# A change to a kernel

A Trainium2 kernel in raw Bass. Each change is traced through the code before it is run; then its result is given, and at the end why.

## The inputs

The reference program's inputs, by name, type and shape:

~~~text
x: float32 [2, 512, 128]
ctx_1024: float32 [2, 154, 128]
mask_BxS2_bk0: bool [2, 154]
mask_BxS_ik0: int32 [2, 512]
L0_xattn_Wq: float32 [32, 128]
L0_xattn_bq: float32 [32]
L0_xattn_Wk: float32 [32, 128]
L0_xattn_bk: float32 [32]
L0_xattn_Wo: float32 [128, 1024]
L0_xattn_bo: float32 [128]
L0_ffn_ln1_w: float32 [128]
L0_ffn_ln1_b: float32 [128]
L0_ffn_ln2_w: float32 [128]
L0_ffn_ln2_b: float32 [128]
L0_ffn_conv_w: float32 [128, 1, 3]
L0_ffn_attn_w: float32 [128, 384]
L0_ffn_proj_w: float32 [128, 128]
L0_ffn_router_w: float32 [128, 4]
L0_ffn_expert_wv: float32 [4, 128, 1024]
L0_ffn_expert_proj: float32 [4, 512, 128]
L1_xattn_Wq: float32 [128, 1024]
L1_xattn_Wkv: float32 [128, 2048]
L1_xattn_Wout: float32 [1024, 128]
L1_xattn_bout: float32 [128]
L1_ffn_Win: float32 [128, 64]
L1_ffn_bin_: float32 [64]
L1_ffn_W1: float32 [64, 16]
L1_ffn_b1: float32 [64, 16]
L1_ffn_W2: float32 [64, 16]
L1_ffn_b2: float32 [64]
L1_ffn_Wout: float32 [64, 128]
L1_ffn_bout: float32 [128]
~~~

## The kernel

This version passes the check below. Parts that the changes do not touch are left out, as marked.

~~~python
from contextlib import ExitStack
import numpy as np
import concourse.bass as bass
from concourse import mybir
F32 = mybir.dt.float32
BF16 = mybir.dt.bfloat16
I32 = mybir.dt.int32
U8 = mybir.dt.uint8
ALU = mybir.AluOpType
ACT = mybir.ActivationFunctionType
AX = mybir.AxisListType
P = 128
B, T, D = 2, 512, 128
QT = T // P
NT = B * QT
KEYS = 154
KM, KR = 128, 26
KPAD = 160
HA, HDA = 8, 4
HB, HDB = 16, 8
HC, HDC = 16, 64
GH = 8
BANK_HEADS = ((0, 3), (3, 6), (6, 8))
UW = GH * KEYS
BLK = GH + GH // 4
E, FF = 4, 512
FC = FF // P
SLOTS = QT + E - 1
NS = B * SLOTS
NEG = -1.0e30
EPS = 1.0e-5
MASK_NEG = 1.0e6
M1 = 64
ROWS = 96
SPLIT = 9 * HDB
SHIFT = SPLIT + 3
HG = 4
(V_LN1W, V_LN1B, V_LN2W, V_LN2B, V_CONV, V_W1, V_B1, V_W2, V_BIN, V_B2, V_BQ, V_BK, V_HM) = (
    0, 1, 2, 3, 4, 7, 15, 23, 31, 32, 33, 34, 35)
V_N = 43
R_BO, R_BOUT1, R_BOUT2, R_RANK, R_N = 0, 1, 2, 3, 4
class Own:
    def __init__(self, eng, sem):
        self.eng, self.sem, self.n = eng, sem, 0
    def __call__(self, ins):
        ins.then_inc(self.sem, 1)
        self.n += 1
    def wait(self):
        self.eng.wait_ge(self.sem, self.n)
class Carve:
    def __init__(self, tensor):
        self.t, self.at = tensor, 0
    def f32(self, cols, rows=P):
        a = self.t[0:rows, self.at:self.at + cols]
        self.at += cols
        return a
    def bf16(self, cols, rows=P):
        return self.f32(cols // 2, rows).bitcast(BF16)
def program(nc, t_in, out):
    ctx = ExitStack()
    with ctx:
        def sb(name, shape, dt=F32):
            return ctx.enter_context(nc.sbuf_tensor(name, shape, dt))
        def sem(name):
            return ctx.enter_context(nc.semaphore(name))
        X = sb("X", [P, NT, D])
        U = sb("U", [P, NT, D])
        XN = sb("XN", [P, NT, D])
        XT = sb("XT", [P, B, T])
        HT = sb("HT", [P, B, T + 2])
# ... lines 71 to 115 left out
        WW = sb("WW", [P, GH, D])
# ... lines 117 to 137 left out
        BIGW = 22000
# ... lines 139 to 141 left out
        PN = [c.f32(BLK * P) for _ in range(2)]
        PT = [c.f32(BLK * P).rearrange("p (n q) -> p n q", n=BLK) for _ in range(2)]
# ... lines 144 to 148 left out
        KTA = c.f32(B * KEYS, HA * HDA).rearrange("p (b k) -> p b k", b=B)
# ... lines 150 to 179 left out
        G = c.f32(2 * FF).rearrange("p (r f) -> p r f", r=2)
        GT = c.f32(2 * FC * P).rearrange("p (r f t) -> p r f t", r=2, f=FC)
        YS = c.f32(B * SLOTS * D).rearrange("p (b s d) -> p b s d", b=B, s=SLOTS)
        assert c.at <= 2 * HB * T
        c.at = 2 * HB * T + 8 * T
        XS = c.f32(SLOTS * D).rearrange("p (s d) -> p s d", s=SLOTS)
        assert c.at <= BIGW, c.at
        XST = [HC2[:].rearrange("p b t -> p (b t)"), HT[:].rearrange("p b t -> p (b t)")]
# ... lines 188 to 190 left out
        RJ = c.f32(GH * B * T).rearrange("p (j t) -> p j t", j=GH)
        inner = c.f32(2 * B * T).rearrange("p (r t) -> p r t", r=2)
        assert c.at <= BIGW, c.at
        PS = ctx.enter_context(nc.psum_tensor("PS", [P, 8, 512], F32))
        scr_qk = nc.dram_tensor("scr_qk", (B, 2, SPLIT, HB, T), BF16, kind="Internal").ap()
        scr_x = [nc.dram_tensor(f"scr_x{b}", (SLOTS * P, D), F32, kind="Internal").ap() for b in range(B)]
        scr_y = [nc.dram_tensor(f"scr_y{b}", (SLOTS * P, D), F32, kind="Internal").ap() for b in range(B)]
        scr_m = nc.dram_tensor("scr_m", (B, 3, HB * QT * P), BF16, kind="Internal").ap()
        F_UNIT = (3, 6, 9)
        F_QKV = (14,30)
        F_LN = 26
        F_LATE = 32
        def prec_jobs():
            for c in range(HC // 2 + 1):
                if c < HC // 2:
                    yield "k", c, 2
                    yield "v", c, 1
                if c >= 1:
                    yield "kk", 2 * c - 2, 1
                    yield "kk", 2 * c - 1, 1
                if c >= 2 and c % 2 == 0:
                    for b in range(B):
                        yield "vw", (c // 2 - 1, b), 1
                        yield "vr", (c // 2 - 1, b), 1
        PREC = list(prec_jobs())
        def fold_bank(n):
            return n % 3 if n < F_LATE else 6 + n % 2
        for b in range(B):
            PREC.insert(F_QKV[b], ("xv", b, 1))
        N_PREC = sum(j[2] for j in PREC)
# ... lines 221 to 226 left out
        LNS = ("a", "u", "b", "m", "c", "d")
# ... lines 228 to 256 left out
        m_ready = [sem(f"m_ready{b}") for b in range(B)]
        st_mm, st_exp, av_step, yg_ready = sem("st_mm"), sem("st_exp"), sem("av_step"), sem("yg_ready")
        y_turned, y_norm, yT_mm, yT_ready, proj_mm, attn_added = (sem(n) for n in (
            "y_turned", "y_norm", "yT_mm", "yT_ready", "proj_mm", "attn_added"))
        logit_mm, routed = sem("logit_mm"), sem("routed")
        chosen_ready, rank_mm, placed = sem("chosen_ready"), sem("rank_mm"), sem("placed")
        slots_zeroed = sem("slots_zeroed")
        scattered = [sem(f"scattered{b}") for b in range(B)]
        slots_loaded = [sem(f"slots_loaded{b}") for b in range(B)]
        slots_stored = [sem(f"slots_stored{b}") for b in range(B)]
        gathered = [sem(f"gathered{b}") for b in range(B)]
        slot_turned, slot_T = sem("slot_turned"), sem("slot_T")
        hid_mm, gate_ready, g_ready, g_turned, gT_ready, moe_mm, y_ready, moe_added = (sem(n) for n in (
            "hid_mm", "gate_ready", "g_ready", "g_turned", "gT_ready", "moe_mm", "y_ready", "moe_added"))
        cb_mm, cb_ready, b2_ready, inner_ready, ww_ready = (sem(n) for n in (
            "cb_mm", "cb_ready", "b2_ready", "inner_ready", "ww_ready"))
        s_in_mm, s_in_ready, relu_ready, ffn_mm, ffn_added = (sem(n) for n in (
            "s_in_mm", "s_in_ready", "relu_ready", "ffn_mm", "ffn_added"))
        stored = sem("stored")
        own_dve = sem("own_dve")
        UNITS = {"A": NT, "C": 2 * NT}
        PER = {"A": 1, "C": 2}
        LN_BANK = 7
        R_AT, R_COLS = 64, (QT + 1) * E
        Z_EARLY, Z_WOUT, Z_SLOT, Z_ALL = 8, 9, 11, 18 + SLOTS
        PARTS = ((0, QT), (QT, NT - 1), (NT - 1, NT))
        S_BANK = (7, 1, 0)
        PIECES = (((0, 2), 2), ((2, 4), 3), ((7, 8), 6), ((4, 6), 4), ((6, 7), 5))
        PART_PIECES = ((0, 1), (3, 4), (2,))
        LAST = 2
        J_JOIN = GH - 2
        J_FIRST = 2
        J_EARLY1 = 4
        J_EARLY = 6
        J_SUM = 6
        Y_BANK = (4, 5, 6, 4)
        M_TURN = 32 + 2
        M_MERGE = 32+10
        S_MAX = (64 - M_MERGE) // 2
        S_TAIL = 17
        S_LN = 21
        S_RANK = 24
        SLOT_PARTS = ((0, QT), (QT, SLOTS))
        N_YT, N_PROJ, N_LNM, N_LOGIT, N_RANK, N_LNC = 0, 1, 3, 3, 4, SLOTS + 4
        U_LNC, U_LND = 7, 2 * QT + 6
        PREA = ([("kk", 0, k) for k in range(3)] + [("vw", 0, k) for k in range(2)] + [("kk", 1, k) for k in range(3)]
                + [("vr", 0, 0)] + [("vw", 1, k) for k in range(2)] + [("vr", 1, 0)])
        def max_parts(m):
            if m < M_MERGE:
                return [((0, 1), 2 * (m % 3), s_mm, s_max, m + 1)]
            k = 2 * (m - M_MERGE)
            return [((j,), 5 + (k + j) % 3, s1_mm, s1_max, k + j + 1) for j in range(2)]
        def av_bank(b, g):
            return 4 + g % 2 if b else 4
        ident = cst[:, 0, :]
        identb, mask_qk, mask_kq = cstb[:, 0, :], cstb[:, 1, :], cstb[:, 2, :]
        block = ctx.enter_context(nc.Block())
        @block.sync
        def _(sp):
# ... lines 316 to 342 left out
            for b in range(B):
                sp.dma_start(scr_x[b].rearrange("(s p) d -> p s d", p=P),
                             zrow[:].unsqueeze(1).to_broadcast([P, SLOTS, D])).then_inc(slots_zeroed, 16)
            for j in range(2):
                sp.dma_start(win2[:, 64 * j:64 * j + 64], i["D_Win"]).then_inc(ld_d, 16)
# ... lines 348 to 374 left out
            for b in range(B):
                sp.wait_ge(scattered[b], 16 * QT)
                if b:
                    sp.wait_ge(slot_turned, len(SLOT_PARTS) * b)
                sp.dma_start(XS, scr_x[b].rearrange("(s p) d -> p s d", p=P)).then_inc(slots_loaded[b], 16)
            for b in range(B):
                sp.wait_ge(y_ready, SLOTS * (b + 1))
                sp.dma_start(scr_y[b].rearrange("(s p) d -> p s d", p=P), YS[:, b]).then_inc(slots_stored[b], 16)
            for k, ((lo, hi), _) in enumerate(PIECES):
                sp.wait_ge(ffn_added, k + 1)
                sp.dma_start(out.rearrange("b (t p) d -> p (b t) d", p=P)[:, lo:hi, :], X[:, lo:hi, :]).then_inc(stored, 16)
            sp.wait_ge(stored, 16 * len(PIECES))
        @block.gpsimd
        def _(pool):
# ... lines 389 to 397 left out
            def ln_rsqrt(name, seqs=range(B), tiles=None):
                for b in seqs:
                    pool.wait_ge(ln_var[name], b + 1)
                    s = slice(*(tiles or (b * QT, b * QT + QT)))
                    pool.tensor_tensor(rstd[:, s], ve[:, s], minus_half[:, s], ALU.pow).then_inc(ln_rstd[name], 1)
# ... lines 403 to 419 left out
            pool.iota(fullk[:], [[0, E], [P, QT]], base=0, channel_multiplier=0, allow_small_or_imprecise_dtypes=True).then_inc(zeroed, 1)
            pool.iota(slotk[:], [[1, SLOTS], [0, E - 1]], base=0, channel_multiplier=0, allow_small_or_imprecise_dtypes=True).then_inc(zeroed, 1)
            for s in range(SLOTS):
                pool.memset(slotw[:, s, :], float(E ** s)).then_inc(zeroed, 1)
            for r, base in enumerate((0, -1)):
# ... lines 425 to 428 left out
            pool.memset(kz, 0.0).then_inc(zeroed, 1)
            unit_norms("A", {NT - 1: lambda: ln_rsqrt("u", (0,))})
            ln_rsqrt("b", (0,))
            ln_rsqrt("u", (1,))
# ... lines 433 to 452 left out
            def scatter(b):
                pool.wait_ge(placed, b + 1)
                pool.wait_ge(slots_zeroed, 16 * B)
                for t in range(QT):
                    pool.indirect_dma_start(scr_x[b], bass.IndirectOffsetOnAxis(ap=pos[:, b, t:t + 1], axis=0),
                                            XN[:, QT * b + t, :], None).then_inc(scattered[b], 16)
            def gather(b):
                pool.wait_ge(slots_stored[b], 16)
                for t in range(QT):
                    pool.indirect_dma_start(XN[:, QT * b + t, :], None, scr_y[b],
                                            bass.IndirectOffsetOnAxis(ap=pos[:, b, t:t + 1], axis=0)).then_inc(gathered[b], 16)
            ln_rsqrt("m", (0,))
            scatter(0)
            ln_rsqrt("m", (1,))
            scatter(1)
            gather(0)
            ln_rsqrt("c", (0,))
            pool.wait_ge(ln_rstd["c"], 1)
            pool.wait_ge(hid_mm, NS)
            pool.memset(PN[0][:, GH * P:BLK * P], 0.0).then_inc(zeroedC, 1)
            def second_blocks():
                pool.wait_ge(unit_norm["C"], 2)
                pool.wait_ge(moe_mm, NS)
                pool.memset(PN[1][:, GH * P:BLK * P], 0.0).then_inc(zeroedC, 1)
                pool.wait_ge(zeroedC, 2)
            pool.wait_ge(zeroedC, 1)
            unit_norms("C", {1: second_blocks, 3: lambda: gather(1), 5: lambda: ln_rsqrt("c", (1,)), 2 * QT + 3: lambda: ln_rsqrt("d", (0,))})
            for part in range(1, len(PARTS)):
                ln_rsqrt("d", (part,), PARTS[part])
        @block.vector
        def _(dve):
            own = Own(dve, own_dve)
            tile = lambda n: slice(n, n + 1)
            def ln_stats(name, src, b, ready, tiles=None):
                ready()
                lo, hi = tiles or (b * QT, b * QT + QT)
                for n in range(lo, hi):
                    own(dve.bn_stats(stats[:, n, :], src[:, n, :]))
                own.wait()
                for n in range(lo, hi):
                    own(dve.bn_aggr(mv[:, n, :], stats[:, n, :]))
                own.wait()
                s = slice(lo, hi)
                dve.tensor_scalar(ve[:, s], mv[:, s, 1], EPS, None, ALU.add).then_inc(ln_var[name], 1)
            def ln_apply(name, src, dst, b, tiles=None):
                dve.wait_ge(ln_rstd[name], b + 1)
                for n in range(*(tiles or (b * QT, b * QT + QT))):
                    dve.tensor_scalar(dst[:, n, :], src[:, n, :], mv[:, n, 0:1], rstd[:, tile(n)],
                                      ALU.subtract, ALU.mult).then_inc(ln_norm[name], 1)
# ... lines 502 to 531 left out
            def add_tile(st, n):
                dve.wait_ge(tile_mm[st], n + 1)
                dve.tensor_tensor(X[:, n, :], PS[:, 6, 0:D], X[:, n, :], ALU.add).then_inc(tile_added[st], 1)
            for b in range(B):
                ln_stats("a", X, b, lambda: dve.wait_ge(ld_x[b], 16))
            dve.wait_ge(ld_vec, 16)
            dve.tensor_scalar(bqA, vec[0:32, V_HM:V_HM + HA], vec[0:32, V_BQ:V_BQ + 1], None, ALU.mult).then_inc(bqA_ready, 1)
# ... lines 539 to 543 left out
            def keys_by_head(b):
                dve.tensor_tensor(KzA[0:HA * HDA, b], KTA[:, b:b + 1, :].to_broadcast([32, HA, KEYS]),
                                  vec[0:32, V_HM:V_HM + HA].unsqueeze(2).to_broadcast([32, HA, KEYS]),
                                  ALU.mult).then_inc(kzA_ready, 1)
# ... lines 548 to 562 left out
            def x_plus(b, row):
                s = slice(QT * b, QT * b + QT)
                own(dve.tensor_tensor(X[:, s, :], X[:, s, :], row.unsqueeze(1).to_broadcast([P, QT, D]), ALU.add))
                own.wait()
            def constants():
                dve.wait_ge(ld_rows, 32)
                for b in range(B):
                    x_plus(b, rowv[:, R_BO, :])
                dve.tensor_scalar(beforeb[:], cst[:, 1, :], 0.0, None, ALU.is_lt).then_inc(consts_ready, 1)
                dve.tensor_copy(cstb[:], cst[:]).then_inc(consts_ready, 1)
                own(dve.tensor_copy(rowbias[:], maskx[:]))
                own.wait()
                own(dve.tensor_scalar(rowbias[:], rowbias[:], -1.0, 1.0, ALU.mult, ALU.add))
                own.wait()
                own(dve.tensor_scalar(rowbias[:], rowbias[:], -MASK_NEG, None, ALU.mult))
# ... lines 578 to 581 left out
            def ln_u_stats(b):
                ln_stats("u", X, b, lambda: dve.wait_ge(tile_added["A"], QT * b + QT))
            def ln_b_stats(b):
                ln_apply("u", X, U, b)
                ln_stats("b", U, b, lambda: dve.wait_ge(ln_norm["u"], QT * b + QT))
            def convolve(b):
                dve.wait_ge(ln_T["b"], b + 1)
                dve.wait_ge(zeroed, Z_ALL)
                h = HT[:, b, :]
                o = HC2[:, b, :]
                own(dve.tensor_scalar(o, h[:, 0:T], vec[:, V_CONV:V_CONV + 1], None, ALU.mult))
                own.wait()
                own(dve.scalar_tensor_tensor(o, h[:, 1:T + 1], vec[:, V_CONV + 1:V_CONV + 2], o, ALU.mult, ALU.add))
                own.wait()
                dve.scalar_tensor_tensor(o, h[:, 2:T + 2], vec[:, V_CONV + 2:V_CONV + 3], o,
                                         ALU.mult, ALU.add).then_inc(conv_ready, 1)
            def rotate(b):
                dve.wait_ge(ld_b, 64)
                for s in range(2):
                    dve.wait_ge(qkv_mm, 4 * b + 2 * s + 2)
                    own(dve.tensor_tensor(qk[:, s], PS[:, 3 + 2 * s, :], cossin[:, 0], ALU.mult))
                    own(dve.tensor_tensor(tsin[:, s], PS[:, 4 + 2 * s, :], cossin[:, 1], ALU.mult))
                own.wait()
                dve.tensor_tensor(qk, qk, tsin, ALU.add).then_inc(qk_ready, 1)
            def split_first():
                dve.wait_ge(qk_ready, 1)
                dve.tensor_copy(P3[:, :, 0, :], qk).then_inc(part_ready[0], 1)
                dve.wait_ge(part_ready[0], 1)
                own(dve.tensor_tensor(qk, qk, P3[:, :, 0, :], ALU.subtract))
                own.wait()
                dve.tensor_copy(P3[:, :, 1, :], qk).then_inc(part_ready[0], 1)
                dve.wait_ge(part_ready[0], 2)
                dve.tensor_tensor(P3[:, :, 2, :], qk, P3[:, :, 1, :], ALU.subtract).then_inc(part_ready[0], 1)
# ... lines 615 to 627 left out
            def split_maxima(b):
                dve.wait_ge(m_turned, b + 1)
                mt = PS[0:HB * QT, 6, 0:P]
                own(dve.tensor_scalar(nmf[:, 0], mt, -1.0, None, ALU.mult))
                own.wait()
                own(dve.tensor_copy(nm3[:, b, 0], nmf[:, 0]))
                own.wait()
                own(dve.tensor_tensor(nmf[:, 1], nmf[:, 0], nm3[:, b, 0], ALU.subtract))
                own.wait()
                own(dve.tensor_copy(nm3[:, b, 1], nmf[:, 1]))
                own.wait()
                dve.tensor_tensor(nm3[:, b, 2], nmf[:, 1], nm3[:, b, 1], ALU.subtract).then_inc(m_split, 1)
            def maximum(m):
                b, n = divmod(m, 32)
                hp, qt = divmod(n, QT)
                for heads, bank, mm_done, max_done, count in max_parts(m):
                    k = len(heads)
                    h = 2 * hp + heads[0]
                    dve.wait_ge(mm_done, count)
                    dve.tensor_reduce(mB[:, b, h:h + k, qt], PS[:, bank:bank + k, 0:(qt + 1) * P],
                                      AX.X, ALU.max).then_inc(max_done, 1)
            def copy_outputs(b, groups):
                for g in groups:
                    dve.wait_ge(av_step, QT * (4 * b + g + 1))
                    if b:
                        dve.wait_ge(y_turned, QT * b)
                    dve.tensor_copy(yg[:, g, :], PS[:, av_bank(b, g), :]).then_inc(yg_ready, 1)
            def normalise_outputs(b):
                for qt in range(QT):
                    n = QT * b + qt
                    dve.wait_ge(y_turned, n + 1)
                    yv = PS[:, Y_BANK[qt], :].rearrange("p (h m) -> p h m", h=HB)
                    own(dve.reciprocal(rB[:, n % 2, :].unsqueeze(2), yv[:, :, HDB:HDB + 1]))
                    own.wait()
                    if b:
                        dve.wait_ge(yT_mm, b)
                    dve.tensor_tensor(yn[:, qt].rearrange("p (h d) -> p h d", h=HB), yv[:, :, 0:HDB],
                                      rB[:, n % 2, :].unsqueeze(2).to_broadcast([P, HB, HDB]), ALU.mult).then_inc(y_norm, 1)
            def add_attention(b):
                dve.wait_ge(proj_mm, b + 1)
                s = slice(QT * b, QT * b + QT)
                dve.tensor_tensor(U[:, s, :], PS[:, 5, :].rearrange("p (t d) -> p t d", t=QT), U[:, s, :],
                                  ALU.add).then_inc(attn_added, 1)
            def x_plus_u(b):
                s = slice(QT * b, QT * b + QT)
                own(dve.tensor_tensor(X[:, s, :], X[:, s, :], U[:, s, :], ALU.add))
                own.wait()
            def route(b):
                s = slice(QT * b, QT * b + QT)
                dve.wait_ge(logit_mm, b + 1)
                L = PS[:, 6, b * QT * E:(b + 1) * QT * E].rearrange("p (n e) -> p n e", e=E)
                dve.tensor_copy(lg[:, 0, s], L).then_inc(routed, 1)
                dve.wait_ge(routed, b + 1)
                own(dve.tensor_reduce(mx[:, 0, s], lg[:, 0, s], AX.X, ALU.max))
                own.wait()
                own(dve.tensor_tensor(lg[:, 1, s], lg[:, 0, s], mx[:, 0, s].unsqueeze(2).to_broadcast([P, QT, E]), ALU.is_equal))
                own.wait()
                own(dve.tensor_tensor(lg[:, 2, s], lg[:, 1, s],
                                      rowv[:, R_RANK, 0:QT * E].rearrange("p (n e) -> p n e", e=E), ALU.mult))
                own.wait()
                own(dve.tensor_reduce(mx[:, 1, s], lg[:, 2, s], AX.X, ALU.max))
                own.wait()
                dve.wait_ge(zeroed, Z_ALL)
                dve.tensor_tensor(chosen[:, b, 0:QT], lg[:, 2, s], mx[:, 1, s].unsqueeze(2).to_broadcast([P, QT, E]),
                                  ALU.is_equal).then_inc(chosen_ready, 1)
            def place_rows(b):
                dve.wait_ge(rank_mm, b + 1)
                R = PS[:, 6, R_AT + b * R_COLS:R_AT + (b + 1) * R_COLS].rearrange("p (t e) -> p t e", e=E)
                own(dve.tensor_tensor(over[:], R[:, QT, :].unsqueeze(2).to_broadcast([P, E, QT]), fullk[:], ALU.is_gt))
                own.wait()
                own(dve.scalar_tensor_tensor(sums[:], lower[:], 0.0, over[:].rearrange("p e k -> p (e k)").unsqueeze(1).to_broadcast([P, 2 * E, E * QT]),
                                             ALU.is_lt, ALU.mult))
                own.wait()
                own(dve.tensor_reduce(place[:], sums[:], AX.X, ALU.add))
                own.wait()
                own(dve.scalar_tensor_tensor(rank[:, 0], place[:, 0:E].unsqueeze(1).to_broadcast([P, QT, E]), float(P), R[:, 0:QT, :],
                                             ALU.mult, ALU.add))
                own(dve.tensor_tensor(past[:], place[:, E:2 * E - 1].unsqueeze(1).to_broadcast([P, SLOTS, E - 1]),
                                      slotk[:], ALU.is_le))
                own.wait()
                own(dve.tensor_tensor(rank[:, 1], rank[:, 0], chosen[:, b, 0:QT], ALU.mult))
                own(dve.tensor_tensor(past[:], past[:], slotw[:], ALU.mult))
                own.wait()
                own(dve.tensor_reduce(posf[:], rank[:, 1], AX.X, ALU.add))
                own(dve.tensor_reduce(slot_ef[:], past[:].rearrange("p s e -> p (s e)"), AX.X, ALU.add))
                own.wait()
                own(dve.tensor_copy(slot_e[:, b], slot_ef[:]))
                dve.tensor_copy(pos[:, b], posf[:]).then_inc(placed, 1)
            def fold_last():
                dve.wait_ge(ld_d, 64)
                for j in range(GH):
                    dve.tensor_scalar(WW[:, j, :], wout2[:], vec[:, V_W2 + j:V_W2 + j + 1], None, ALU.mult).then_inc(ww_ready, 1)
                dve.tensor_scalar(b2r[:], ones[0:M1, :], vec[0:M1, V_B2:V_B2 + 1], None, ALU.mult).then_inc(b2_ready, 1)
                dve.wait_ge(cb_mm, 1)
                dve.tensor_tensor(cbias[:], PS[:, LN_BANK, 0:D], rowv[:, R_BOUT2, :], ALU.add).then_inc(cb_ready, 1)
            def ln_m(b):
                ln_stats("m", U, b, lambda: dve.wait_ge(attn_added, b + 1))
                x_plus_u(b)
                dve.wait_ge(v_ready, B)
                ln_apply("m", U, XN, b)
            def gates(n):
                dve.wait_ge(gate_ready, n + 1)
                if n >= 2:
                    dve.wait_ge(g_turned, n - 1)
                dve.tensor_tensor(G[:, n % 2], sg[:, n % 2], PS[:, 2 * (n % 2) + 1, :], ALU.mult).then_inc(g_ready, 1)
            def keep_slot(n):
                b, i = divmod(n, SLOTS)
                dve.wait_ge(moe_mm, n + 1)
                dve.tensor_copy(YS[:, b, i], PS[:, 5, 0:D]).then_inc(y_ready, 1)
            def add_experts(b):
                dve.wait_ge(gathered[b], 16 * QT)
                s = slice(QT * b, QT * b + QT)
                dve.tensor_tensor(X[:, s, :], X[:, s, :], XN[:, s, :], ALU.add).then_inc(moe_added, 1)
            for m in range(M_TURN):
                maximum(m)
# ... lines 743 to 750 left out
                    copy_outputs(0, (step // QT - 1,))
            split_maxima(1)
            copy_outputs(0, range(S_MAX // QT, 4))
            normalise_outputs(0)
            add_attention(0)
            ln_m(0)
            copy_outputs(1, (0,))
            fold_last()
            route(0)
            place_rows(0)
            copy_outputs(1, (1, 2, 3))
            normalise_outputs(1)
            for n in range(NS):
                gates(n)
                if n >= 2:
                    keep_slot(n - 2)
                if n == N_PROJ:
                    add_attention(1)
                    ln_stats("m", U, 1, lambda: dve.wait_ge(attn_added, 2))
                    x_plus_u(1)
                    ln_apply("m", U, XN, 1)
                elif n == N_LOGIT:
                    route(1)
                elif n == N_RANK:
                    place_rows(1)
                elif n == N_LNC:
                    add_experts(0)
                    ln_stats("c", X, 0, lambda: dve.wait_ge(moe_added, 1))
                    ln_apply("c", X, XN, 0)
                    dve.wait_ge(ln_norm["c"], QT)
                    x_plus(0, rowv[:, R_BOUT1, :])
            def ln_c_stats():
                add_experts(1)
                ln_stats("c", X, 1, lambda: dve.wait_ge(moe_added, B))
            def ln_c_second():
                ln_apply("c", X, XN, 1)
                dve.wait_ge(ln_norm["c"], NT)
                x_plus(1, rowv[:, R_BOUT1, :])
            def ln_d_first():
                ln_apply("d", X, XN, 0)
                dve.wait_ge(ln_norm["d"], QT)
                dve.wait_ge(cb_ready, 1)
                x_plus(0, cbias[:])
            units("C", lambda u: rowbias[:, tile(u // 2)], {
                0: lambda: keep_slot(NS - 2),
                1: lambda: keep_slot(NS - 1),
                4: ln_c_stats,
                5: ln_c_second,
                2 * QT + 3: lambda: ln_stats("d", X, 0, lambda: dve.wait_ge(tile_added["C"], QT)),
                2 * QT + 5: ln_d_first})
            def sum_inner(b, js):
                def part(i):
                    i.then_inc(inner_ready, 1)
# ... lines 804 to 817 left out
            def add_last(b):
                for k in PART_PIECES[b]:
                    (lo, hi), bank = PIECES[k]
                    dve.wait_ge(ffn_mm, k + 1)
                    dve.tensor_tensor(X[:, lo:hi, :], PS[:, bank, 0:(hi - lo) * D].rearrange("p (t d) -> p t d", d=D),
                                      X[:, lo:hi, :], ALU.add).then_inc(ffn_added, 1)
            add_tile("C", NT - 2)
            ln_stats("d", X, 1, lambda: dve.wait_ge(tile_added["C"], NT - 1), PARTS[1])
            sum_inner(0, range(1))
            ln_apply("d", X, XN, 1, PARTS[1])
            sum_inner(0, range(1, J_SUM))
            add_tile("C", NT - 1)
            ln_stats("d", X, 2, lambda: dve.wait_ge(tile_added["C"], NT), PARTS[2])
            ln_apply("d", X, XN, 2, PARTS[2])
            sum_inner(0, range(J_SUM, GH))
# ... lines 833 to 840 left out
        def _(act):
            def copy(dst, src, scale=1.0):
                return act.activation(dst, src, ACT.Copy, scale=scale)
            def ln_out(name, dst, w=None, bias=None, seqs=range(B)):
                for b in seqs:
                    act.wait_ge(ln_turned[name], b + 1)
                    if w is None:
                        copy(dst[:, b, :], PS[:, LN_BANK, :]).then_inc(ln_T[name], 1)
                    else:
                        act.activation(dst[:, b, :], PS[:, LN_BANK, :], ACT.Identity,
                                       scale=w, bias=bias).then_inc(ln_T[name], 1)
# ... lines 852 to 868 left out
            def copy_A(m0, m1):
                for m in range(m0, m1):
                    kind, b, k = PREA[m]
                    bank = 3 + m % 3
                    act.wait_ge(preA_mm, 1 + m + 1)
                    if kind == "kk":
                        h0, h1 = BANK_HEADS[k]
                        copy(kkA[:, b, h0 * KEYS:h1 * KEYS], PS[:, bank, 0:(h1 - h0) * KEYS], 0.5).then_inc(preA_act, 1)
                    elif kind == "vw":
                        copy(vwAm[:, b, 512 * k:512 * k + 512], PS[:, bank, :]).then_inc(preA_act, 1)
                    else:
                        copy(vwAr[:, b].rearrange("p g o -> p (g o)"), PS[:, bank, 0:2 * D]).then_inc(preA_act, 1)
# ... lines 881 to 911 left out
            ln_out("a", XT, seqs=(1,))
            units("A", {0: lambda: copy_A(7, 10), 1: lambda: copy_A(10, len(PREA)), NT: lambda: copy_C(0, F_UNIT[0]),
                        NT + 1: lambda: copy_C(F_UNIT[0], F_UNIT[1])})
            ln1 = (vec[:, V_LN1W:V_LN1W + 1], vec[:, V_LN1B:V_LN1B + 1])
            ln_out("b", HT[:, :, 2:T + 2], *ln1, seqs=(0,))
            copy_C(F_UNIT[1], F_LN)
            ln_out("b", HT[:, :, 2:T + 2], *ln1, seqs=(1,))
            copy_C(F_LN, len(PREC))
            act.wait_ge(scr_written[B - 1], 16 * 6)
            def turn_outputs(b):
                act.wait_ge(yT_mm, b + 1)
                copy(yT[:].rearrange("p t q -> p (t q)"), PS[:, LN_BANK, :]).then_inc(yT_ready, 1)
            ln2 = (vec[:, V_LN2W:V_LN2W + 1], vec[:, V_LN2B:V_LN2B + 1])
            def slots_out(b, part):
                lo, hi = SLOT_PARTS[part]
                act.wait_ge(slot_turned, len(SLOT_PARTS) * b + part + 1)
                act.activation(XST[b][:, lo * P:hi * P], PS[:, LN_BANK, 0:(hi - lo) * P], ACT.Identity,
                               scale=ln2[0], bias=ln2[1]).then_inc(slot_T, 1)
            def copy_gates(n):
                act.wait_ge(g_turned, n + 1)
                if n >= 2:
                    act.wait_ge(moe_mm, n - 1)
                copy(GT[:, n % 2].rearrange("p f t -> p (f t)"), PS[:, 4, :]).then_inc(gT_ready, 1)
            for n in range(B * 4 * QT * 2):
                s, pair = divmod(n, 2)
                w = T - P * (s % QT)
                act.wait_ge(st_mm, n + 1)
                if s >= 2:
                    act.wait_ge(av_step, s - 1)
                slot = 4 * (s % 2) + 2 * pair
                act.activation(PTb[:, slot:slot + 2, 0:w], PS[:, 2 * pair:2 * pair + 2, 0:w], ACT.Exp,
                               scale=float(HDB) ** -0.5).then_inc(st_exp, 1)
                if n == 2 * S_TAIL + 1:
                    turn_outputs(0)
                if n == 2 * S_LN + 1:
                    ln_out("m", XT, *ln2, seqs=(0,))
            for part in range(len(SLOT_PARTS)):
                slots_out(0, part)
            for n in range(NS):
                act.wait_ge(hid_mm, n + 1)
                if n >= 2:
                    act.wait_ge(g_ready, n - 1)
                act.activation(sg[:, n % 2], PS[:, 2 * (n % 2), :], ACT.Silu).then_inc(gate_ready, 1)
                if n == N_YT:
                    turn_outputs(1)
                elif n == N_LNM:
                    ln_out("m", XT, *ln2, seqs=(1,))
                if n >= 1:
                    copy_gates(n - 1)
                if n == SLOTS - 1:
                    for part in range(len(SLOT_PARTS)):
                        slots_out(1, part)
                elif n == N_LNC + 1:
                    ln_out("c", XT, seqs=(0,))
            copy_gates(NS - 1)
            def ln_d_out(b):
                lo, hi = PARTS[b]
                act.wait_ge(ln_turned["d"], b + 1)
                copy(XT[:].rearrange("p b t -> p (b t)")[:, lo * P:hi * P], PS[:, LN_BANK, 0:(hi - lo) * P]).then_inc(ln_T["d"], 1)
            def inner_input(b):
                lo, hi = PARTS[b]
                act.wait_ge(s_in_mm, b + 1)
                act.activation(sT[:, lo * P:hi * P], PS[:, S_BANK[b], 0:(hi - lo) * P], ACT.Identity,
                               bias=vec[:, V_BIN:V_BIN + 1]).then_inc(s_in_ready, 1)
                act.wait_ge(s_in_ready, b + 1)
            def inner_units(b, js):
                c = slice(PARTS[b][0] * P, PARTS[b][1] * P)
                for j in js:
                    act.activation(RJ[:, j, c], sT[:, c], ACT.Relu, scale=vec[:, V_W1 + j:V_W1 + j + 1],
                                   bias=vec[:, V_B1 + j:V_B1 + j + 1]).then_inc(relu_ready, 1)
            def first_inner():
                inner_input(0)
                inner_units(0, range(J_FIRST))
            units("C", {U_LNC: lambda: ln_out("c", XT, seqs=(1,)), U_LND: lambda: ln_d_out(0),
                        2 * NT - 1: first_inner, 2 * NT: lambda: inner_units(0, range(J_FIRST, J_EARLY))})
            ln_d_out(1)
            inner_input(1)
# ... lines 989 to 995 left out
        def _(pe):
            def mm(o, lhsT, rhs, start=True, stop=True):
                return pe.matmul(o, lhsT, rhs, start=start, stop=stop)
            def turn(name, src, seqs=range(B)):
                for b in seqs:
                    pe.wait_ge(ln_norm[name], QT * b + QT)
                    if b:
                        pe.wait_ge(ln_T[name], b)
                    for t in range(QT):
                        i = pe.transpose(PS[:, LN_BANK, t * P:t * P + P], src[:, QT * b + t, :], ident)
                    i.then_inc(ln_turned[name], 1)
            def units(st, kk, vwm, vwr, between={}):
                n_u, per = UNITS[st], PER[st]
                for u in range(n_u + 3):
                    if u < n_u:
                        n, hg = divmod(u, per)
                        b, t = divmod(n, QT)
                        if t == 0 and hg == 0:
# ... lines 1014 to 1041 left out
                    if 2 <= u <= n_u + 1:
# ... lines 1043 to 1046 left out
                        elif st == "A":
                            pe.wait_ge(preA_act, len(PREA))
                        else:
                            pe.wait_ge(gT_ready, NS)
                            pe.wait_ge(y_ready, NS)
                        for k in range(BLK):
                            i = pe.transpose(PS[:, 3 + k // 4, (k % 4) * P:(k % 4) * P + P],
# ... lines 1054 to 1130 left out
            def first_gap():
                fold_A(3, 7)
                turn("a", XN, (1,))
                fold_A(7, 10)
            def second_gap():
                fold_C(F_UNIT[0], F_UNIT[1])
                turn("b", XN, (0,))
# ... lines 1138 to 1140 left out
            def queries_keys(b):
                pe.wait_ge(conv_ready, b + 1)
                if b:
                    pe.wait_ge(qk_ready, b)
                else:
                    pe.wait_ge(tile_added["A"], NT)
                for s in range(4):
                    mm(PS[:, 3 + s, :], aqkv[:, s, :], HC2[:, b, :]).then_inc(qkv_mm, 1)
# ... lines 1149 to 1158 left out
            def turn_maxima(b):
                pe.wait_ge(*((s1_max, 2 * (64 - M_MERGE)) if b else (s_max, 32)))
                if b:
                    pe.wait_ge(m_split, b)
                pe.transpose(PS[0:HB * QT, 6, 0:P], mB[:, b].rearrange("p h t -> p (h t)"), ident).then_inc(m_turned, 1)
# ... lines 1164 to 1183 left out
            for m in range(32):
                scores_for_maximum(m)
                if m >= 2 and m % 2 == 0 and late < len(PREC):
                    fold_C(late, late + 1)
                    late += 1
            fold_C(late, len(PREC))
            for m in range(32, M_MERGE):
                scores_for_maximum(m)
# ... lines 1192 to 1194 left out
            def outputs(s):
                bg, kt = divmod(s, QT)
                b, g = divmod(bg, 4)
                pe.wait_ge(st_exp, 2 * s + 2)
                if s == 0:
                    pe.wait_ge(v_ready, B)
                if kt == 0:
# ... lines 1202 to 1205 left out
                    elif bg == 5:
                        pe.wait_ge(attn_added, 1)
                    elif bg >= 6:
                        pe.wait_ge(yg_ready, bg - 1)
# ... lines 1210 to 1212 left out
                i.then_inc(av_step, 1)
            def turn_outputs(b, tiles):
                for qt in tiles:
                    if qt == 0:
                        pe.wait_ge(yg_ready, 4 * b + 4)
                        pe.wait_ge(m_split, B)
                        if b:
                            pe.wait_ge(routed, b)
                    if qt == QT - 1:
                        pe.wait_ge(y_norm, QT * b + 1)
                    for g in range(4):
                        i = pe.transpose(PS[:, Y_BANK[qt], g * P:g * P + P], yg[:, g, qt * P:qt * P + P], ident)
                    i.then_inc(y_turned, 1)
            def turn_normalised(b):
                pe.wait_ge(y_norm, QT * b + QT)
                if b:
                    pe.wait_ge(cb_ready, 1)
                for qt in range(QT):
                    i = pe.transpose(PS[:, LN_BANK, qt * P:qt * P + P], yn[:, qt], ident)
                i.then_inc(yT_mm, 1)
            def project_outputs(b):
                pe.wait_ge(yT_ready, b + 1)
                for qt in range(QT):
                    i = mm(PS[:, 5, qt * P:qt * P + P], yT[:, qt], projw[:])
                i.then_inc(proj_mm, 1)
            def logits(b):
                pe.wait_ge(ln_T["m"], b + 1)
                for t in range(QT):
                    n = QT * b + t
                    i = mm(PS[:, 6, n * E:n * E + E], XT[:, b, t * P:t * P + P], rw[:])
                i.then_inc(logit_mm, 1)
            def rank_rows(b):
                pe.wait_ge(chosen_ready, b + 1)
                R = PS[:, 6, R_AT + b * R_COLS:R_AT + (b + 1) * R_COLS].rearrange("p (t e) -> p t e", e=E)
                mm(R, beforeb[:], chosen[:, b], stop=False)
                for t in range(QT):
                    i = mm(R[:, t + 1:, :], onesb[:], chosen[:, b, t:t + 1, :].to_broadcast([P, QT - t, E]),
                           start=False, stop=t == QT - 1)
                i.then_inc(rank_mm, 1)
            def turn_slots(b, part):
                lo, hi = SLOT_PARTS[part]
                if part == 0:
                    pe.wait_ge(slots_loaded[b], 16)
                    pe.wait_ge(cb_ready, 1)
                    pe.wait_ge(ln_T["m"], b + 1)
                else:
                    pe.wait_ge(slot_T, len(SLOT_PARTS) * b + part)
                for t in range(lo, hi):
                    i = pe.transpose(PS[:, LN_BANK, (t - lo) * P:(t - lo) * P + P], XS[:, t, :], ident)
                i.then_inc(slot_turned, 1)
            slot_of = []
            def load_slots(b):
                pe.wait_ge(placed, b + 1)
                packed = pe.value_load(slot_e[0:1, b, 0:1], min_val=0, max_val=E ** SLOTS - 1)
                for t in range(SLOTS):
                    slot_of.append(pe.snap((packed >> (2 * t)) & (E - 1)))
            for s in range(2 * 16):
                b, step = divmod(s, 16)
                if s == 16:
                    outputs(s - 1)
                if step == 0:
                    pe.wait_ge(ones_ready, 16 * B)
                    pe.wait_ge(m_ready[b], 16)
                g, kt = divmod(step, QT)
                w = T - kt * P
                for pair in range(2):
# ... lines 1279 to 1294 left out
                if s == 16:
                    turn_outputs(0, range(QT))
                    turn_normalised(0)
                elif s == S_TAIL + 1:
# ... lines 1299 to 1303 left out
                    pe.wait_ge(b2_ready, 1)
                    mm(PS[:, LN_BANK, 0:D], b2r[:], wout2[0:M1, :]).then_inc(cb_mm, 1)
                elif s == S_RANK:
                    rank_rows(0)
            outputs(31)
            turn_slots(0, 0)
            turn_outputs(1, range(QT - 1))
            turn_slots(0, 1)
            load_slots(0)
            turn_outputs(1, (QT - 1,))
            wv_flat = wv.rearrange("p e n -> p (e n)")
            pj_flat = pj.rearrange("p e f d -> p (e f d)")
            def hidden(n):
                b, i = divmod(n, SLOTS)
                if n == 0:
                    pe.wait_ge(ld_moe, 32)
                if i == 0:
                    pe.wait_ge(slot_T, len(SLOT_PARTS) * (b + 1))
                if n >= 2:
                    pe.wait_ge(g_ready, n - 1)
                x = XST[b][:, i * P:i * P + P]
                mm(PS[:, 2 * (n % 2), :], x, wv_flat[:, bass.ds(slot_of[n] * (2 * FF), FF)])
                mm(PS[:, 2 * (n % 2) + 1, :], x, wv_flat[:, bass.ds(slot_of[n] * (2 * FF) + FF, FF)]).then_inc(hid_mm, 1)
            def turn_gates(n):
                pe.wait_ge(g_ready, n + 1)
                if n >= 1:
                    pe.wait_ge(gT_ready, n)
                for f in range(FC):
                    i = pe.transpose(PS[:, 4, f * P:f * P + P], G[:, n % 2, f * P:f * P + P], ident)
                i.then_inc(g_turned, 1)
            def project(n):
                pe.wait_ge(gT_ready, n + 1)
                if n >= 1:
                    pe.wait_ge(y_ready, n)
                else:
                    pe.wait_ge(attn_added, B)
                for f in range(FC):
                    i = mm(PS[:, 5, 0:D], GT[:, n % 2, f, :], pj_flat[:, bass.ds(slot_of[n] * (FC * D) + f * D, D)],
                           start=f == 0, stop=f == FC - 1)
                i.then_inc(moe_mm, 1)
            for n in range(NS):
                hidden(n)
                if n == N_YT:
                    turn_normalised(1)
                elif n == N_PROJ:
                    project_outputs(1)
                elif n == N_LNM:
                    turn("m", XN, (1,))
                elif n == N_RANK:
                    rank_rows(1)
                if n >= 1:
                    turn_gates(n - 1)
                if n >= 2:
                    project(n - 2)
                if n == N_LOGIT:
                    logits(1)
                elif n == SLOTS - 1:
                    load_slots(1)
                    for part in range(len(SLOT_PARTS)):
                        turn_slots(1, part)
                elif n == N_LNC + 1:
                    turn("c", XN, (0,))
            pe.wait_ge(g_ready, NS)
            def last_gates():
                turn_gates(NS - 1)
                project(NS - 2)
            def turn_d(b):
                lo, hi = PARTS[b]
                pe.wait_ge(ln_norm["d"], hi)
                if b:
                    pe.wait_ge(ln_T["d"], b)
                    pe.wait_ge(s_in_ready, 1)
                for t in range(hi - lo):
                    i = pe.transpose(PS[:, LN_BANK, t * P:t * P + P], XN[:, lo + t, :], ident)
                i.then_inc(ln_turned["d"], 1)
            def inner_input(b):
                lo, hi = PARTS[b]
                pe.wait_ge(ln_T["d"], b + 1)
                if b == 1:
                    pe.wait_ge(unit_shift["C"], 6 * NT)
                mm(PS[:, S_BANK[b], 0:(hi - lo) * P], win2[:],
                   XT[:].rearrange("p b t -> p (b t)")[:, lo * P:hi * P]).then_inc(s_in_mm, 1)
            def last_outputs(b):
                pe.wait_ge(inner_ready, (GH + 1) * (b + 1))
                for k in PART_PIECES[b]:
                    (lo, hi), bank = PIECES[k]
                    for t in range(lo, hi):
                        i = mm(PS[:, bank, (t - lo) * P:(t - lo) * P + P], inner[:, 0, t * P:t * P + P], wout2[:])
                    i.then_inc(ffn_mm, 1)
            def second_input():
                turn_d(1)
                inner_input(1)
            units("C", kkC, vwCm, vwCr, {
                0: last_gates, 1: lambda: project(NS - 1),
                U_LNC: lambda: turn("c", XN, (1,)), U_LND: lambda: turn_d(0),
                2 * NT - 1: lambda: inner_input(0), 2 * NT + 1: second_input})
            turn_d(2)
            inner_input(2)
# ... lines 1402 to 1409 left out
def _rope():
    f32 = np.float32
    inv = (f32(1.0) / f32(10000.0) ** (np.arange(0, HDB, 2, dtype=f32) / f32(HDB))).astype(f32)
    fr = np.arange(T, dtype=f32)[:, None] * inv[None, :]
    emb = np.concatenate([fr, fr], axis=1)
    sign = np.where(np.arange(HDB) < HDB // 2, -1.0, 1.0).astype(f32)
    cos, sin = np.cos(emb), np.sin(emb) * sign
    return np.ascontiguousarray(np.stack([np.repeat(cos.T, HB, 0), np.repeat(sin.T, HB, 0)], 1), f32)
def _consts():
    i = np.arange(P)
    later = i[None, :] > i[:, None]
    return np.ascontiguousarray(np.stack([np.eye(P), np.where(later, NEG, 0.0), np.where(later.T, NEG, 0.0)], 1), np.float32)
def _layout(a):
# ... lines 1423 to 1438 left out
    rows[R_RANK, 0:NT * E] = np.tile(np.arange(E, 0, -1), NT)
# ... lines 1440 to 1455 left out
def kernel(**inputs):
    import concourse.bacc as bacc
    from concourse.bass_utils import run_bass_kernel_spmd
    arrays = {f"in_{k}": np.ascontiguousarray(v) for k, v in _layout({k: np.asarray(v) for k, v in inputs.items()}).items()}
    nc = bacc.Bacc("TRN2", target_bir_lowering=False, num_devices=1)
    t_in = {k[3:]: nc.dram_tensor(k, a.shape, mybir.dt.from_np(a.dtype), kind="ExternalInput").ap()
            for k, a in arrays.items()}
    out = nc.dram_tensor("out", (B, T, D), F32, kind="ExternalOutput").ap()
    program(nc, t_in, out)
    r = run_bass_kernel_spmd(nc, [arrays], core_ids=[0])
    return r.results[0]["out"]
~~~

## The check

Each version is built for the chip and then run in the instruction-level simulator with its race detector on. The run must end, and the outputs must be finite and agree with the reference within bounds. A version can fail by a data race, a semaphore race, a deadlock, NaN or inf, wrong values, a read of memory that it has not written, or a refusal by the build. The simulator fills memory that was never written with NaN and refuses most reads of bytes that still belong to an earlier tile. The race detector takes semaphore waits and drains, with what follows from them, as order. Queue order serves between TensorE's matmuls and transposes, except in the row-tile case below; on another engine it does not order a compute instruction's write after an earlier compute instruction's read, whatever the distance. It also counts as data races, when nothing orders them, two engines on one PSUM bank and 32-partition quadrant, reads included; two matmuls from different row tiles of one tiling mode into one bank and quadrant; and two Pool instructions in which different Q7 cores both read or both write the same 16 partitions, the cores being counted from each operand's start partition. A wait on an engine's compute instruction covers its earlier compute instructions. Most reads of SBUF or PSUM bytes last written under another tensor's name are refused, padding included.

## Change 1, to the kernel above

~~~diff
--- before.py
+++ after.py
@@ -266,8 +266,8 @@
         slots_stored = [sem(f"slots_stored{b}") for b in range(B)]
         gathered = [sem(f"gathered{b}") for b in range(B)]
         slot_turned, slot_T = sem("slot_turned"), sem("slot_T")
-        hid_mm, gate_ready, g_ready, g_turned, gT_ready, moe_mm, y_ready, moe_added = (sem(n) for n in (
-            "hid_mm", "gate_ready", "g_ready", "g_turned", "gT_ready", "moe_mm", "y_ready", "moe_added"))
+        hid_mm, val_mm, gate_ready, g_ready, g_turned, gT_ready, moe_mm, y_ready, moe_added = (sem(n) for n in (
+            "hid_mm", "val_mm", "gate_ready", "g_ready", "g_turned", "gT_ready", "moe_mm", "y_ready", "moe_added"))
         cb_mm, cb_ready, b2_ready, inner_ready, ww_ready = (sem(n) for n in (
             "cb_mm", "cb_ready", "b2_ready", "inner_ready", "ww_ready"))
         s_in_mm, s_in_ready, relu_ready, ffn_mm, ffn_added = (sem(n) for n in (
@@ -297,7 +297,7 @@
         S_LN = 21
         S_RANK = 24
         SLOT_PARTS = ((0, QT), (QT, SLOTS))
-        N_YT, N_PROJ, N_LNM, N_LOGIT, N_RANK, N_LNC = 0, 1, 3, 3, 4, SLOTS + 4
+        N_LNM, N_RANK, N_LNC = 2, 3, SLOTS + 4
         U_LNC, U_LND = 7, 2 * QT + 6
         PREA = ([("kk", 0, k) for k in range(3)] + [("vw", 0, k) for k in range(2)] + [("kk", 1, k) for k in range(3)]
                 + [("vr", 0, 0)] + [("vw", 1, k) for k in range(2)] + [("vr", 1, 0)])
@@ -468,7 +468,7 @@
             gather(0)
             ln_rsqrt("c", (0,))
             pool.wait_ge(ln_rstd["c"], 1)
-            pool.wait_ge(hid_mm, NS)
+            pool.wait_ge(val_mm, NS)
             pool.memset(PN[0][:, GH * P:BLK * P], 0.0).then_inc(zeroedC, 1)
             def second_blocks():
                 pool.wait_ge(unit_norm["C"], 2)
@@ -727,6 +727,7 @@
                 ln_apply("m", U, XN, b)
             def gates(n):
                 dve.wait_ge(gate_ready, n + 1)
+                dve.wait_ge(val_mm, n + 1)
                 if n >= 2:
                     dve.wait_ge(g_turned, n - 1)
                 dve.tensor_tensor(G[:, n % 2], sg[:, n % 2], PS[:, 2 * (n % 2) + 1, :], ALU.mult).then_inc(g_ready, 1)
@@ -760,16 +761,16 @@
             place_rows(0)
             copy_outputs(1, (1, 2, 3))
             normalise_outputs(1)
+            add_attention(1)
+            ln_stats("m", U, 1, lambda: dve.wait_ge(attn_added, 2))
             for n in range(NS):
                 gates(n)
                 if n >= 2:
                     keep_slot(n - 2)
-                if n == N_PROJ:
-                    add_attention(1)
-                    ln_stats("m", U, 1, lambda: dve.wait_ge(attn_added, 2))
+                if n == 0:
                     x_plus_u(1)
                     ln_apply("m", U, XN, 1)
-                elif n == N_LOGIT:
+                elif n == N_LNM:
                     route(1)
                 elif n == N_RANK:
                     place_rows(1)
@@ -947,14 +948,13 @@
                     ln_out("m", XT, *ln2, seqs=(0,))
             for part in range(len(SLOT_PARTS)):
                 slots_out(0, part)
+            turn_outputs(1)
             for n in range(NS):
                 act.wait_ge(hid_mm, n + 1)
                 if n >= 2:
                     act.wait_ge(g_ready, n - 1)
                 act.activation(sg[:, n % 2], PS[:, 2 * (n % 2), :], ACT.Silu).then_inc(gate_ready, 1)
-                if n == N_YT:
-                    turn_outputs(1)
-                elif n == N_LNM:
+                if n == N_LNM:
                     ln_out("m", XT, *ln2, seqs=(1,))
                 if n >= 1:
                     copy_gates(n - 1)
@@ -1227,6 +1227,7 @@
                 pe.wait_ge(y_norm, QT * b + QT)
                 if b:
                     pe.wait_ge(cb_ready, 1)
+                    pe.wait_ge(slot_T, len(SLOT_PARTS))
                 for qt in range(QT):
                     i = pe.transpose(PS[:, LN_BANK, qt * P:qt * P + P], yn[:, qt], ident)
                 i.then_inc(yT_mm, 1)
@@ -1313,7 +1314,7 @@
             turn_outputs(1, (QT - 1,))
             wv_flat = wv.rearrange("p e n -> p (e n)")
             pj_flat = pj.rearrange("p e f d -> p (e f d)")
-            def hidden(n):
+            def gate_half(n):
                 b, i = divmod(n, SLOTS)
                 if n == 0:
                     pe.wait_ge(ld_moe, 32)
@@ -1322,8 +1323,11 @@
                 if n >= 2:
                     pe.wait_ge(g_ready, n - 1)
                 x = XST[b][:, i * P:i * P + P]
-                mm(PS[:, 2 * (n % 2), :], x, wv_flat[:, bass.ds(slot_of[n] * (2 * FF), FF)])
-                mm(PS[:, 2 * (n % 2) + 1, :], x, wv_flat[:, bass.ds(slot_of[n] * (2 * FF) + FF, FF)]).then_inc(hid_mm, 1)
+                mm(PS[:, 2 * (n % 2), :], x, wv_flat[:, bass.ds(slot_of[n] * (2 * FF), FF)]).then_inc(hid_mm, 1)
+            def value_half(n):
+                b, i = divmod(n, SLOTS)
+                x = XST[b][:, i * P:i * P + P]
+                mm(PS[:, 2 * (n % 2) + 1, :], x, wv_flat[:, bass.ds(slot_of[n] * (2 * FF) + FF, FF)]).then_inc(val_mm, 1)
             def turn_gates(n):
                 pe.wait_ge(g_ready, n + 1)
                 if n >= 1:
@@ -1342,12 +1346,13 @@
                            start=f == 0, stop=f == FC - 1)
                 i.then_inc(moe_mm, 1)
             for n in range(NS):
-                hidden(n)
-                if n == N_YT:
+                if n == 0:
                     turn_normalised(1)
-                elif n == N_PROJ:
+                gate_half(n)
+                if n == 0:
                     project_outputs(1)
-                elif n == N_LNM:
+                value_half(n)
+                if n == N_LNM:
                     turn("m", XN, (1,))
                 elif n == N_RANK:
                     rank_rows(1)
@@ -1355,7 +1360,7 @@
                     turn_gates(n - 1)
                 if n >= 2:
                     project(n - 2)
-                if n == N_LOGIT:
+                if n == N_LNM:
                     logits(1)
                 elif n == SLOTS - 1:
                     load_slots(1)
~~~

### Trace

1. The diff, hunk by hunk.
 - Semaphores: `val_mm` is added beside `hid_mm`.
 - Constants: `N_LNM, N_RANK, N_LNC = 2, 3, 11`. `N_YT`, `N_PROJ`, `N_LOGIT` go.
 - Pool: the wait before the memset of `PN[0]` becomes `val_mm` NS = 14.
 - DVE `gates`: adds a wait on `val_mm` n+1 (banks 1 and 3).
 - DVE loop: `add_attention(1)` and `ln_stats("m", U, 1)` move before the loop; `x_plus_u(1)` and `ln_apply` move to n = 0, `route(1)` to 2, `place_rows(1)` to 3.
 - ACT: `turn_outputs(1)` moves before the loop; `ln_out("m")` of sequence 1 moves to n = 2.
 - PE `turn_normalised(1)`: adds `slot_T` 2 (bank 7).
 - PE `hidden` is split into `gate_half` (banks 0/2, `hid_mm`) and `value_half` (banks 1/3, `val_mm`).
 - PE loop: `turn_normalised(1)` precedes `gate_half(0)`, `project_outputs(1)` stands between the halves, turn "m" and `logits(1)` are at n = 2, `rank_rows(1)` at 3.

2. Names. `val_mm` is created in the same tuple with nine names on both sides. The printed lines hold no remaining use of the three removed constants or of `hidden`. It is one more semaphore; the total cannot be formed from the printed lines, and growth is one.

3. Can the prologue to slot 0 lock up? PE has issued `turn_slots(0,0)`, `turn_outputs(1, range(3))`, `turn_slots(0,1)`, `load_slots(0)` and the last turn. `turn_normalised(1)` waits for `y_norm` 8, `cb_ready` 1 and `slot_T` 2. DVE reaches `y_norm` 8 in `normalise_outputs(1)`, ahead of its new wait. ACT reaches `slot_T` 2 in `slots_out(0, part)`, ahead of its moved `turn_outputs(1)`. Then `yT_mm` is 2, ACT copies and `yT_ready` is 2. PE meanwhile issues `gate_half(0)`, then `project_outputs(1)`, which waits `yT_ready` 2 and gives `proj_mm` 2. DVE's `add_attention(1)` needs just that. PE goes on to `value_half(0)` with no DVE wait between. No cycle here.

4. Bank 7. Does the earlier transpose overwrite slot rows that ACT is reading? Formerly `hidden(0)` waited `slot_T` 2 before the transpose; now the added `pe.wait_ge(slot_T, len(SLOT_PARTS))` does so. DVE's read of bank 7 for `cbias` is covered by `cb_ready`. The next writer is turn "m" at n = 2: ACT's read of bank 7 into `yT` ended before `yT_ready` 2, which PE waited for at n = 0. After that `turn_slots(1,0)` waits `ln_T["m"]` 2, ACT's read of the turned sequence 1. Each use of the bank has a wait in front.

5. Bank 5. `Y_BANK[1]` is 5, read by `normalise_outputs(1)`; `y_norm` 8 was waited before `project_outputs(1)` writes it. The four matmuls use separate columns and each has `start=True`; nothing accumulates over two of them. `project(0)` waits `attn_added` 2 before writing bank 5 again. Bank 4 is first written by `turn_gates(0)` after `g_ready` 1, which follows all of DVE's normalising.

6. Banks 0 to 3. For n = 0, `slot_T` 2 comes after all the Exp reads in ACT's order, and a wait on a compute instruction covers the engine's earlier compute instructions. For n = 1 the same wait serves banks 2 and 3. For n = 2, `gate_half(2)` waits `g_ready` 1: `gates(0)` read bank 1 and itself waited `gate_ready` 1, the Silu read of bank 0. `value_half(2)` has no wait of its own, but it follows on the same queue after that wait, so bank 1 is free. For n = 13, `g_ready` 12 covers slot 11 in the same manner. Silu(n) reads bank 0 or 2 after `hid_mm` n+1 while PE writes bank 1 or 3: different banks.

7. Does DVE read a value bank too early, now that `hid_mm` fires on the gate? `dve.wait_ge(val_mm, n + 1)` stands before the multiply, and the increment is on the value matmul itself. The Trainium skill's PSUM page asks for exactly that: the increment attached to the producing matmul.

8. Loop trips on DVE. n = 0: `gates(0)`, `x_plus_u(1)` with its `own.wait()`, then `ln_apply` waits `ln_rstd["m"]` 2. Pool's `ln_rsqrt("m", (1,))` stands after `scatter(0)`, which needs `placed` 1 and `slots_zeroed` 32, both independent of this loop; `ln_var["m"]` 2 came before the loop. Order on U: `ln_stats` waits `attn_added` 2, so `x_plus_u` and `ln_apply` read finished sums. X and U rows are otherwise untouched between old and new place by `gates(0)` and `gates(1)`.

9. n = 1. PE: `gate_half(1)`, `value_half(1)`, `turn_gates(0)` with `g_ready` 1, giving `g_turned` 1. ACT: Silu(1), `copy_gates(0)`, `gT_ready` 1. DVE: `gates(1)` gives `g_ready` 2. Nothing here waits for a moved block that lies later.

10. n = 2, where turn "m" and `logits(1)` share a trip. PE: `gate_half(2)` on `g_ready` 1, `value_half(2)`, turn "m" on `ln_norm["m"]` 8 from DVE's trip 0 and `ln_T["m"]` 1. Then `turn_gates(1)` needs `g_ready` 2 and `gT_ready` 1, `project(0)` needs `gT_ready` 1, and `logits(1)` needs `ln_T["m"]` 2. ACT: Silu(2) on `hid_mm` 3, then `ln_out("m")` on `ln_turned` 2, before `copy_gates(1)` on `g_turned` 2; so `ln_T["m"]` 2 does not depend on the logits. DVE: `gates(2)` on `gate_ready` 3, `val_mm` 3, `g_turned` 1; `keep_slot(0)` on `moe_mm` 1, issued before the logits; `route(1)` on `logit_mm` 2. No cycle.

11. n = 3. PE: both halves on `g_ready` 2, then `rank_rows(1)` on `chosen_ready` 2 from DVE's trip 2, then `turn_gates(2)` on `g_ready` 3 and `project(1)`. DVE: `gates(3)` on `gate_ready` 4, `keep_slot(1)` on `moe_mm` 2, `place_rows(1)` on `rank_mm` 2. ACT Silu(3) needs `hid_mm` 4 and `g_ready` 2. Bank 6: `logits(1)` follows the `y_norm` 8 reads; `rank_rows(1)` writes only after `route(1)` copied its logits. Its `start` clears the whole bank's bits, but all other contents have been read.

12. n = 6 and 7. `load_slots(1)` waits `placed` 2 from trip 3. `slots_loaded[1]` needs `scatter(1)` and `slot_turned` 2. `gate_half(7)` waits `slot_T` 4 and `value_half(7)` reads the same `XST[1]` behind it on PE.

13. Tail. Pool's `val_mm` 14 is incremented after the last value matmul, so it covers the gate matmul too and is no weaker than before. Which bytes `PN[0]` shares is partly left out. ACT after `copy_gates(13)` holds `g_turned` 14, hence `g_ready` 14 and `val_mm` 14. `units` is partly left out and not guessed at. Trip 11 on DVE and 12 on PE keep their old content.

14. Forecast. No fault was found. The riskiest access is the transpose of `turn_normalised(1)` into bank 7 ahead of slot 0's old wait; the added `slot_T` wait closes it. The second is DVE's read of the value bank, closed by the `val_mm` wait. A pass is expected, the remaining doubt lying in the unprinted parts.

Verdict before the run: it passes the check (chance of passing: 92 in 100).

### Result

The version passed the check. It also gave the right result on a Trainium2 chip.

## Why change 1 passed

A near version failed with a data race:

~~~text
PsumBankConflict: PSUM bank conflict (core 0): PE WRITE(PS) and the earlier Activation READ(PS) both use PSUM bank 7, partitions 0-31, and nothing orders them: the earlier instruction is Activation instruction #217 and engine PE is only synchronized with Activation instructions through #216.
Prior Instruction I-1975 : ACT Activation wait:S[slot_turned]>=2 out=[dt.float32@HC2_set+512:[[1024, 128], [1, 384]]] in=[dt.float32@PS_set+3584:[[4096, 128], [1, 384]], dt.float32@vec_set+3:[[43, 128], [1, 1]], dt.float32@vec_set+2:[[43, 128], [1, 1]], 0] func=ActivationFunctionType.Identity  update:S[slot_T]++1
[cut]
~~~

From that version to this one:

~~~diff
--- before.py
+++ after.py
@@ -1228,4 +1228,5 @@
                 if b:
                     pe.wait_ge(cb_ready, 1)
+                    pe.wait_ge(slot_T, len(SLOT_PARTS))
                 for qt in range(QT):
                     i = pe.transpose(PS[:, LN_BANK, qt * P:qt * P + P], yn[:, qt], ident)
~~~

PE now issues `turn_normalised(1)` before `gate_half(0)`. Its transposes write all of bank 7, where `turn_slots(0, 1)` has just put the last three slots of sequence 0 and ACT's `slots_out(0, 1)` reads them. The wait on `slot_T` 2 used to stand in `hidden(0)`, ahead of these transposes; it still stands in `gate_half(0)`, which now comes too late. The added `pe.wait_ge(slot_T, len(SLOT_PARTS))` puts it in front again.

The near version lacks only that line. Its message names the reader: ACT #217 waits `slot_turned>=2`, reads 384 columns at PS offset 3584 (7 × 512, so bank 7) and increments `slot_T`. That is `slots_out(0, 1)`. PE was synchronized through #216, likely `slots_out(0, 0)`, whose increment `turn_slots(0, 1)` waits for. The PE writer is not named; likely it is a transpose of `turn_normalised(1)`.

The deciding rule is in the PSUM page and the message alike: two engines on one bank and quadrant need an order between them. `y_norm` 8 and `cb_ready` 1 order PE after DVE, not after this ACT read.

The split of the matmuls holds because `gates(n)` waits `val_mm` n+1, incremented by the value matmul itself. The chip run of this version was right; the near version on a chip is not run.

The trace in hindsight. Step 4 decided it: it found that the wait formerly in `hidden(0)` shielded bank 7 and that the added line replaces it. Step 7 closed the other risk, the value bank, and steps 3 and 9 to 12 the possible cycles. Recounted: NS 14, N_LNC 11, `slot_T` 2 and 4, `g_ready` 12 for slot 11. Step 13 left the bytes behind `PN[0]` and the body of `units` open, and step 2 the semaphore total; the pass settles those for this build and simulator run, and the chip run gave the right result.

To carry over. When a PSUM write on PE is moved ahead of a block, list the waits inside that block and check that those protecting the written bank from another engine's read still stand before the write.
